# A change to a kernel

A Trainium2 kernel in Tile for eight cores. Each change is traced through the code before it is run; then its result is given, and at the end why.

## The inputs

From the reference program:

~~~python
kernel_name = 'mk_cond_resid_d2_seqx_r2_bfb44b'
_drawn_inputs = setup_float32
def setup_float32(seed: int=0):
    np.random.seed(seed)
    _w = jnp.asarray
    def _rec_inputs():
        import jax
        import jax.numpy as jnp
        _rk = jax.random.key(0)
        x = 7.22e-05 + 1 * jax.random.normal(jax.random.fold_in(_rk, 1), (16, 512, 1024), jnp.float32)
        _lenS = 512 - jax.random.randint(jax.random.fold_in(_rk, 7), (16,), 0, max(1, 512 // 4) + 1, jnp.int32)
        _lenS2 = 512 - jax.random.randint(jax.random.fold_in(_rk, 8), (16,), 0, max(1, 512 // 4) + 1, jnp.int32)
        cond_2048 = jax.random.bernoulli(jax.random.fold_in(_rk, 11), 0.5063, (16, 1024)).astype(jnp.float32)
        return (x, cond_2048)
    x, cond_2048 = _rec_inputs()
    def _L0_cond_setup():
        import jax, jax.numpy as jnp
        import numpy as np
        NH = 8
        NEG = -1e+30
        key = jax.random.key(0)
        k1, k2, k3, k4 = jax.random.split(key, 4)
        B, D, T = (4, 512, 1024)
        x = jax.random.normal(k1, (B, D, T), dtype=jnp.float32)
        mask = jax.random.randint(k2, (B, T), 0, 2).astype(jnp.float32)
        lim = float(np.sqrt(6.0 / (D + D)))
        Wq = jax.random.uniform(k3, (D, D), dtype=jnp.float32, minval=-lim, maxval=lim)
        Wo = jax.random.uniform(k4, (D, D), dtype=jnp.float32, minval=-lim, maxval=lim)
        return {'x': x, 'mask': mask, 'Wq': Wq, 'Wo': Wo}
    _L0_cond_all = _L0_cond_setup()
    _L0_cond_in = {k: v for k, v in _L0_cond_all.items() if k in ('Wq', 'Wo')}
    del _L0_cond_all
    def _L1_cond_setup():
        import jax, jax.numpy as jnp
        import numpy as np
        key = jax.random.key(0)
        k1, k2, k3 = jax.random.split(key, 3)
        B, L, D, K = (4, 2048, 1024, 4)
        x = jax.random.normal(k1, (B, L, D), dtype=jnp.float32)
        w = jax.random.normal(k2, (K, 1, D), dtype=jnp.float32) * 0.1
        b = jax.random.normal(k3, (D,), dtype=jnp.float32) * 0.1
        return {'x': x, 'w': w, 'b': b}
    _L1_cond_all = _L1_cond_setup()
    _L1_cond_in = {k: v for k, v in _L1_cond_all.items() if k in ('b',)}
    del _L1_cond_all
    return {'x': x, 'cond_2048': cond_2048, 'L0_cond_Wq': _L0_cond_in['Wq'], 'L0_cond_Wo': _L0_cond_in['Wo'], 'L1_cond_b': _L1_cond_in['b']}
def setup_float32(seed=0):
    import zlib
    import numpy as np
    out = dict(_drawn_inputs(seed))
    spreads = {}
    factors = {}
    for name, (base, spread) in spreads.items():
        noise = np.random.default_rng([zlib.crc32(name.encode()), seed]).standard_normal(out[name].shape)
        drawn = base * np.exp(spread * noise) if base else spread * noise
        out[name] = jnp.asarray(drawn.astype(out[name].dtype))
    for name, factor in factors.items():
        out[name] = (out[name] * factor).astype(out[name].dtype)
    return out
def setup_inputs():
    return {k: jnp.asarray(v).astype(jnp.bfloat16) for k, v in setup_float32(0).items()}
~~~

## The kernel

This version passes the check below. Lines that stand in the diff are not repeated here, as marked.

~~~python
from contextlib import ExitStack
import ml_dtypes
import numpy as np
from concourse import bass, mybir
from concourse.libnrt import CoreAddress, logical_to_physical_core_id
from concourse.replica_groups import get_dma_mask_from_physical
BF = mybir.dt.bfloat16
F32 = mybir.dt.float32
I32 = mybir.dt.uint32
ET = mybir.EngineType
ALU = mybir.AluOpType
ACTF = mybir.ActivationFunctionType
AX = mybir.AxisListType
D, T, NH, DK, K = 512, 1024, 8, 64, 16
NQ = 576
HQ = NQ // 2
WIN = 112
NW = 5
WROWS = [112, 112, 112, 112, 64]
N = 127
SHIFT = 40.0
def input_shard_spec():
    return {}
def _consts():
    f = np.arange(64)
    pos = np.concatenate([15 + np.arange(112), np.arange(15), [0]])
    ang = 2 * np.pi * np.outer(pos, f) / N
    FT = np.zeros((128, 128))
    FT[:, :64] = np.cos(ang)
    FT[:, 64:] = -np.sin(ang)
    FT[127, :] = 0
    FT[:, 64] = 0
    FT[127, 64] = 1
    m = 15 + np.arange(112)
    al = np.full(64, 2.0 / N)
    al[0] = 1.0 / N
    a2 = 2 * np.pi * np.outer(f, m) / N
    GA = np.concatenate([al[:, None] * np.cos(a2), -al[:, None] * np.sin(a2)], 0)
    GB = np.concatenate([-al[:, None] * np.sin(a2), -al[:, None] * np.cos(a2)], 0)
    GB[64, :] = 1.0
    lag = 15 - np.arange(16)
    a3 = 2 * np.pi * np.outer(lag, f) / N
    CW = np.zeros((18, 128))
    CW[:16, :64] = np.cos(a3)
    CW[:16, 64:] = np.cos(a3)
    CW[16, :] = 1.0
    CV = np.zeros((18, 128))
    CV[:16, :64] = -np.sin(a3)
    CV[:16, 64:] = -np.sin(a3)
    CV[:, 64] = 0
    CV[17, 64] = 1.0
# ... lines 52 to 137 stand in the diff
        nc.vector.tensor_scalar(gat[:], posf[:], float(NQ), -float(NQ), op0=ALU.min, op1=ALU.add)
        nc.vector.tensor_tensor(gat[:], gat[:], mbf, op=ALU.mult)
        nc.vector.tensor_scalar(gat[:], gat[:], float(NQ), None, op0=ALU.add)
        idxG = cp.tile([128, 16], I32, name="idxG")
        nc.vector.tensor_copy(idxG[:], gat[:])
        rone = cp.tile([128, 1], BF, name="rone")
# ... lines 144 to 302 stand in the diff
~~~

## The check

Each version is built for the chip and then run in the instruction-level simulator with its race detector on. The run must end, and the outputs must be finite and agree with the reference within bounds. A version can fail by a data race, a semaphore race, a deadlock, NaN or inf, wrong values, a read of memory that it has not written, or a refusal by the build. The simulator fills memory that was never written with NaN and refuses most reads of bytes that still belong to an earlier tile. Tile gives a tile its slot at its first write; tiles of one tag take their slots in the order in which the code first writes them, while other ready work may be reordered; a deadlock over slots is found when the kernel is built.

## Change 1, to the kernel above

~~~diff
--- before.py
+++ after.py
@@ -52,86 +52,83 @@
     ident = np.eye(128)
     ut = np.triu(np.ones((128, 128)), 1)
     ones = np.ones((128, 128))
-    pack = np.zeros((128, 128 * 6 + 112 * 2))
     parts = [FT, ident, ut, ones, np.pad(CW, ((0, 110), (0, 0))), np.pad(CV, ((0, 110), (0, 0))), GA, GB]
+    parts.append(np.arange(128)[:, None] * np.ones((1, 16)))
     pack = np.concatenate(parts, 1)
     return pack.astype(ml_dtypes.bfloat16)
 def kernel(tc, ins, outs):
     nc = tc.nc
     x, cond, Wq, Wo, bias = (ins[k] for k in ("x", "cond_2048", "L0_cond_Wq", "L0_cond_Wo", "L1_cond_b"))
     out = outs[0]
+    SYNC = lambda: mybir.DependencyInfo(mybir.DependencyClass.Sync, mybir.DependencyReason.DATA)
     with ExitStack() as es:
         cp = es.enter_context(tc.tile_pool(name="const", bufs=1))
         wk = es.enter_context(tc.tile_pool(name="work", bufs=2))
-        sm = es.enter_context(tc.tile_pool(name="small", bufs=4))
-        big = es.enter_context(tc.tile_pool(name="big", bufs=3, space=bass.MemoryType.PSUM))
-        gp = es.enter_context(tc.tile_pool(name="gp", bufs=2, space=bass.MemoryType.PSUM))
+        sm = es.enter_context(tc.tile_pool(name="small", bufs=3))
+        psS = es.enter_context(tc.tile_pool(name="psS", bufs=2, space=bass.MemoryType.PSUM))
+        psA = es.enter_context(tc.tile_pool(name="psA", bufs=2, space=bass.MemoryType.PSUM))
+        psF = es.enter_context(tc.tile_pool(name="psF", bufs=2, space=bass.MemoryType.PSUM))
         dr = es.enter_context(tc.tile_pool(name="dr", bufs=1, space=bass.MemoryType.DRAM))
         pid = nc.sync.partition_id()
+        pida = nc.scalar.partition_id()
+        NPK = 128 * 6 + 112 * 2 + 16
         wq_n = cp.tile([128, 4, 512], BF, name="wq_n")
+        pk = cp.tile([128, NPK], BF, name="pk")
+        mrow = cp.tile([16, 128], BF, name="mrow")
+        xs = [cp.tile([128, 4, T], BF, name=f"xs{b}") for b in range(2)]
+        xw = [cp.tile([128, NW, T], BF, name=f"xw{b}") for b in range(2)]
+        cb = cp.tile([32, T], BF, name="cb")
+        wow = cp.tile([128, NW, 512], BF, name="wow")
+        zt = cp.tile([128, 2340], BF, name="zt")
+        onec = nc.inline_tensor(np.ones((1, NW * T), dtype=ml_dtypes.bfloat16), name="ones_c")
+        qc = [nc.dram_tensor(f"qc{b}", [NQ, 520], BF) for b in range(2)]
+        fo = [dr.tile([NQ + 1, 640], BF, name=f"fo{b}") for b in range(2)]
+        nc.vector.memset(zt[:], 0.0)
+        nc.scalar.dma_start(out=pk[:], in_=nc.inline_tensor(_consts(), name="pack_c")[:, :])
         nc.sync.dma_start(out=wq_n[:], in_=Wq.rearrange("(o p) i -> p o i", p=128))
-        pk = cp.tile([128, 128 * 6 + 112 * 2], BF, name="pk")
-        nc.sync.dma_start(out=pk[:], in_=nc.inline_tensor(_consts(), name="pack_c")[:, :])
-        FT, IDN, UT, ONE, CW, CV = (pk[:, 128 * i:128 * (i + 1)] for i in range(6))
-        GA, GB = pk[:, 768:880], pk[:, 880:992]
-        msk = cp.tile([128, 2, 8], BF, name="msk")
-        with nc.allow_non_contiguous_dma("mask"):
-            nc.sync.dma_start(out=msk[:], in_=cond[bass.ds(pid * 2, 2), :].rearrange("b (tt p) -> p b tt", p=128))
-        xs = [None, None]
-        for b in range(2):
-            xs[b] = wk.tile([128, 4, T], BF, name="xs")
-        xw = [cp.tile([128, NW, T], BF, name=f"xw{b}") for b in range(2)]
+        nc.scalar.dma_start(out=mrow[:], in_=cond[bass.ds(pida * 2, 2), :].rearrange("b (tt p) -> (b tt) p", p=128))
         for h in range(2):
             nc.sync.dma_start(out=xs[0][:, 2 * h:2 * h + 2, :], in_=x[bass.ds(pid * 2, 1), 256 * h:256 * h + 256, :].rearrange("o (j p) t -> p (o j) t", p=128))
-        cb = cp.tile([32, T], BF, name="cb")
-        nc.vector.memset(cb[:], 1.0)
-        nc.sync.dma_start(out=cb[0:16, :], in_=cond[:, :])
-        nc.sync.dma_start(out=cb[17:18, :], in_=bias.rearrange("(o t) -> o t", o=1))
-        wow = cp.tile([128, NW, 512], BF, name="wow")
-        nc.gpsimd.memset(wow[:, 0, :], 0.0)
-        nc.gpsimd.memset(wow[:, 4, :], 0.0)
-        zt = cp.tile([128, 2340], BF, name="zt")
-        nc.gpsimd.memset(zt[:], 0.0)
-        qc = [dr.tile([NQ, 520], BF, name=f"qc{b}") for b in range(2)]
-        fo = [dr.tile([NQ + 1, 640], BF, name=f"fo{b}") for b in range(2)]
+        zf = []
         for b in range(2):
-            nc.sync.dma_start(out=qc[b][:, :].rearrange("n c -> (n c)").rearrange("(p f) -> p f", p=128), in_=zt[:])
+            zf.append(nc.scalar.dma_start(out=qc[b][:, :].rearrange("n c -> (n c)").rearrange("(p f) -> p f", p=128), in_=zt[:]))
         nc.sync.dma_start(out=xs[1][:], in_=x[bass.ds(pid * 2 + 1, 1), :, :].rearrange("o (j p) t -> p (o j) t", p=128))
-        nc.sync.dma_start(out=wow[0:112, 0:4, :], in_=Wo[0:448, :].rearrange("(i p) c -> p i c", p=112))
-        nc.sync.dma_start(out=wow[0:64, 4, :], in_=Wo[448:512, :])
-        for i in range(1, NW):
-            nc.sync.dma_start(out=wow[112:127, i, :], in_=Wo[112 * i - 15:112 * i, :])
+        FT, IDN, UT, ONE, CW, CV = (pk[:, 128 * i:128 * (i + 1)] for i in range(6))
+        GA, GB, PIX = pk[:, 768:880], pk[:, 880:992], pk[:, 992:1008]
+        qn = [cp.tile([128, 8, 4, 130], BF, name=f"qn{b}") for b in range(2)]
+        V = [cp.tile([128, 4, 4, 130], BF, name=f"V{b}") for b in range(2)]
+        V5 = [cp.tile([128, 2, 4, 130], BF, name=f"V5{b}") for b in range(2)]
+        qT = [cp.tile([128, 4, NQ], BF, name=f"qT{b}") for b in range(2)]
+        bd = [cp.tile([128, 4, 128], BF, name=f"bd{b}") for b in range(2)]
+        EB = [cp.tile([128, 2, 4, 640], BF, name=f"EB{i}") for i in range(2)]
+        E5 = [cp.tile([128, 640], BF, name=f"E5{i}") for i in range(2)]
         for b in range(2):
-            nc.gpsimd.memset(xw[b][:, 0, :], 0.0)
-            nc.gpsimd.memset(xw[b][:, 4, :], 0.0)
-            nc.gpsimd.memset(xw[b][96:128, :, :], 1.0)
-            nc.gpsimd.memset(xw[b][96:127, 0, :], 0.0)
-            xb = x[bass.ds(pid * 2 + b, 1), :, :]
-            nc.sync.dma_start(out=xw[b][0:112, 0:4, :], in_=xb[:, 0:448, :].rearrange("o (i p) c -> p (o i) c", p=112))
-            nc.sync.dma_start(out=xw[b][0:64, 4, :], in_=xb[:, 448:512, :].rearrange("o p c -> p (o c)"))
-            for i in range(1, NW):
-                nc.sync.dma_start(out=xw[b][112:127, i, :], in_=xb[:, 112 * i - 15:112 * i, :].rearrange("o p c -> p (o c)"))
+            nc.gpsimd.memset(qn[b][:, :, :, 0:1], 1.0)
+            nc.gpsimd.memset(qn[b][:, :, :, 129:130], 1.0)
         wqT = cp.tile([128, 4, 512], BF, name="wqT")
         for j in range(4):
-            pt = gp.tile([128, 512], BF, name="gpt", tag="gp")
+            pt = psF.tile([128, 512], BF, name="gpt", tag="f")
             for o in range(4):
                 nc.tensor.transpose(pt[:, 128 * o:128 * o + 128], wq_n[:, o, 128 * j:128 * j + 128], IDN)
             nc.any.tensor_copy(wqT[:, j, :], pt[:])
+        pmk = psA.tile([128, 16], BF, name="pmk", tag="a")
+        nc.tensor.transpose(pmk[:], mrow[:], IDN[0:16, 0:16])
         mb = cp.tile([128, 2, 8], BF, name="mb")
-        nc.vector.tensor_scalar(mb[:], msk[:], 1.0, None, op0=ALU.is_equal)
+        nc.vector.tensor_scalar(mb[:].rearrange("p b t -> p (b t)"), pmk[:], 1.0, None, op0=ALU.is_equal)
         mp = cp.tile([128, 2, 8], BF, name="mp")
         nc.vector.memset(mp[:, :, 0:1], 0.0)
         for tt in range(1, 8):
             nc.vector.tensor_tensor(mp[:, :, tt:tt + 1], mp[:, :, tt - 1:tt], mb[:, :, tt - 1:tt], op=ALU.add)
-        pp = gp.tile([128, 16], F32, name="pp", tag="gp")
+        pp = psA.tile([128, 16], F32, name="pp", tag="a")
         nc.tensor.matmul(pp[:], lhsT=UT, rhs=mb[:].rearrange("p b t -> p (b t)"), start=True, stop=False)
         nc.tensor.matmul(pp[:], lhsT=ONE, rhs=mp[:].rearrange("p b t -> p (b t)"), start=False, stop=True)
         mbf = mb[:].rearrange("p b t -> p (b t)")
         posf = cp.tile([128, 16], F32, name="posf")
         nc.vector.tensor_copy(posf[:], pp[:])
         inv = cp.tile([128, 16], F32, name="inv")
-        nc.vector.tensor_scalar(inv[:], mbf, -4096.0, 4096.0, op0=ALU.mult, op1=ALU.add)
-        nc.vector.tensor_tensor(inv[:], inv[:], posf[:], op=ALU.add)
+        nc.vector.scalar_tensor_tensor(inv[:], in0=posf[:], scalar=-4096.0, in1=PIX, op0=ALU.add, op1=ALU.subtract)
+        nc.vector.tensor_tensor(inv[:], inv[:], mbf, op=ALU.mult)
+        nc.vector.scalar_tensor_tensor(inv[:], in0=inv[:], scalar=4096.0, in1=PIX, op0=ALU.add, op1=ALU.add)
         idxS = cp.tile([128, 16], I32, name="idxS")
         nc.vector.tensor_copy(idxS[:], inv[:])
         gat = cp.tile([128, 16], F32, name="gat")
@@ -144,159 +141,308 @@
         nc.vector.memset(rone[:], 1.0 / T)
         nshift = cp.tile([128, 1], F32, name="nshift")
         nc.vector.memset(nshift[:], -SHIFT)
-        qn = [cp.tile([128, 8, 4, 130], BF, name=f"qn{b}") for b in range(2)]
-        V = [cp.tile([128, 4, 4, 130], BF, name=f"V{b}") for b in range(2)]
-        V5 = [cp.tile([128, 2, 4, 130], BF, name=f"V5{b}") for b in range(2)]
-        qT = [cp.tile([128, 4, NQ], BF, name=f"qT{b}") for b in range(2)]
-        bd = [cp.tile([128, 4, 128], BF, name=f"bd{b}") for b in range(2)]
         for b in range(2):
-            nc.gpsimd.memset(qn[b][:, :, :, 0:1], 1.0)
-            nc.gpsimd.memset(qn[b][:, :, :, 129:130], 1.0)
-            nc.gpsimd.memset(V5[b][:], 0.0)
-            nc.gpsimd.memset(bd[b][:], 0.0)
-        EB = [cp.tile([128, 2, 4, 640], BF, name=f"EB{i}") for i in range(2)]
-        E5 = [cp.tile([128, 640], BF, name=f"E5{i}") for i in range(2)]
-        for i in range(2):
-            nc.gpsimd.memset(EB[i][:, :, :, NQ:640], 1.0)
-            nc.gpsimd.memset(E5[i][:, NQ:640], 1.0)
+            nc.vector.memset(V5[b][64:128, 0], 0.0)
+            nc.vector.memset(V5[b][0:64, 1], 0.0)
+            nc.vector.memset(bd[b][:], 0.0)
         W2 = cp.tile([128, T], BF, name="W2")
         V2 = cp.tile([128, T], BF, name="V2")
         fwo = cp.tile([128, 4, 640], BF, name="fwo")
-        def conv_setup():
-            for c in range(2):
-                for (M, dst) in ((CW, W2), (CV, V2)):
-                    pw = gp.tile([128, 512], F32, name="pw", tag="gp")
-                    nc.tensor.matmul(pw[:], lhsT=M[0:18, :], rhs=cb[0:18, 512 * c:512 * c + 512], start=True, stop=True)
-                    nc.any.tensor_copy(dst[:, 512 * c:512 * c + 512], pw[:])
-            for j in range(4):
-                pw = big.tile([128, 2, 512], F32, name="pf", tag="big")
-                for i in range(NW):
-                    o = pw[:, i // 4, 128 * (i % 4):128 * (i % 4) + 128]
-                    nc.tensor.matmul(o, lhsT=wow[0:127, i, 128 * j:128 * j + 128], rhs=FT[0:127, :], start=True, stop=True)
-                nc.any.tensor_copy(fwo[:, j, 0:512], pw[:, 0, :])
-                nc.any.tensor_copy(fwo[:, j, 512:640], pw[:, 1, 0:128])
         ctxn = [cp.tile([128, 5, 512], BF, name=f"ctxn{b}") for b in range(2)]
         cT = [cp.tile([128, 5, 4, 128], BF, name=f"cT{b}") for b in range(2)]
+        def late_loads():
+            nc.vector.memset(cb[:], 1.0)
+            nc.vector.memset(wow[96:128, 0, :], 0.0)
+            nc.vector.memset(wow[64:128, 4, :], 0.0)
+            nc.sync.dma_start(out=cb[0:16, :], in_=cond[:, :])
+            nc.sync.dma_start(out=cb[17:18, :], in_=bias.rearrange("(o t) -> o t", o=1))
+            nc.sync.dma_start(out=wow[0:112, 0:4, :], in_=Wo[0:448, :].rearrange("(i p) c -> p i c", p=112))
+            nc.sync.dma_start(out=wow[0:64, 4, :], in_=Wo[448:512, :])
+            for i in range(1, NW):
+                nc.sync.dma_start(out=wow[112:127, i, :], in_=Wo[112 * i - 15:112 * i, :])
+            for i in range(2):
+                nc.vector.memset(EB[i][:, :, :, NQ:640], 1.0)
+                nc.vector.memset(E5[i][:, NQ:640], 1.0)
+        def late_xw(b):
+            nc.vector.memset(xw[b][96:128, 0, :], 0.0)
+            nc.vector.memset(xw[b][64:128, 4, :], 0.0)
+            xb = x[bass.ds(pid * 2 + b, 1), :, :]
+            nc.sync.dma_start(out=xw[b][0:112, 0:4, :], in_=xb[:, 0:448, :].rearrange("o (i p) c -> p (o i) c", p=112))
+            nc.sync.dma_start(out=xw[b][0:64, 4, :], in_=xb[:, 448:512, :].rearrange("o p c -> p (o c)"))
+            for i in range(1, NW):
+                nc.sync.dma_start(out=xw[b][112:127, i, :], in_=xb[:, 112 * i - 15:112 * i, :].rearrange("o p c -> p (o c)"))
+            nc.sync.dma_start(out=xw[b][127:128, :, :].rearrange("p i c -> p (i c)"), in_=onec[:, :])
         def qproj(b):
+            sc = []
             for tt in range(8):
-                pq = gp.tile([128, 512], F32, name="pq", tag="gp")
+                pq = psF.tile([128, 512], F32, name="pq", tag="f")
                 for j in range(4):
                     nc.tensor.matmul(pq[:], lhsT=xs[b][:, j, 128 * tt:128 * tt + 128], rhs=wqT[:, j, :], start=(j == 0), stop=(j == 3))
-                nc.vector.tensor_copy(qn[b][:, tt, :, 1:129], pq[:].rearrange("p (h d) -> p h d", h=4))
-                nc.gpsimd.indirect_dma_start(
+                if tt % 2:
+                    nc.scalar.copy(qn[b][:, tt, :, 1:129], pq[:].rearrange("p (h d) -> p h d", h=4))
+                else:
+                    nc.vector.tensor_copy(qn[b][:, tt, :, 1:129], pq[:].rearrange("p (h d) -> p h d", h=4))
+                s = nc.gpsimd.indirect_dma_start(
                     out=qc[b][:, :], out_offset=bass.IndirectOffsetOnAxis(ap=idxS[:, 8 * b + tt:8 * b + tt + 1], axis=0),
                     in_=qn[b][:, tt].rearrange("p h d -> p (h d)"), in_offset=None,
                     bounds_check=NQ - 1, oob_is_err=False)
-            nc.sync.dma_start(out=V[b][:].rearrange("p k h d -> p k (h d)"), in_=qc[b][0:512, :].rearrange("(k p) c -> p k c", p=128))
-            nc.sync.dma_start(out=V5[b][0:64, 0].rearrange("p h d -> p (h d)"), in_=qc[b][512:576, :])
-            nc.sync.dma_start(out=V5[b][64:128, 1].rearrange("p h d -> p (h d)"), in_=qc[b][512:576, :])
-            pm = gp.tile([128, 4], F32, name="pm", tag="gp")
-            for j in range(4):
-                for tt in range(8):
-                    nc.tensor.matmul(pm[:, j:j + 1], lhsT=qn[b][:, tt, j, 1:129], rhs=rone[:], start=(tt == 0), stop=(tt == 7))
-            nc.vector.tensor_copy(cT[b][:, 4, :, 64], pm[:])
+                for o in sc:
+                    tc.declare_no_dep(s.ins, o.ins, reason="distinct rows")
+                tc.add_manual_dep(s.ins, zf[b].ins.name, SYNC(), reason="after the zero fill")
+                sc.append(s)
+            for (o_, i_) in ((V[b][:].rearrange("p k h d -> p k (h d)"), qc[b][0:512, :].rearrange("(k p) c -> p k c", p=128)),
+                             (V5[b][0:64, 0].rearrange("p h d -> p (h d)"), qc[b][512:576, :]),
+                             (V5[b][64:128, 1].rearrange("p h d -> p (h d)"), qc[b][512:576, :])):
+                ld = nc.sync.dma_start(out=o_, in_=i_)
+                for s in sc:
+                    tc.add_manual_dep(ld.ins, s.ins.name, SYNC(), reason="all rows scattered")
+        def qtrans(b):
             for p in range(4):
-                pt = gp.tile([128, NQ], BF, name="pqt", tag="gp")
+                pt = psF.tile([128, NQ], BF, name="pqt", tag="f")
                 for k in range(4):
                     nc.tensor.transpose(pt[:, 128 * k:128 * k + 128], V[b][:, k, p, 1:129], IDN)
                 nc.tensor.transpose(pt[:, 512:576], V5[b][0:64, 0, p, 1:129], IDN[0:64, 0:64])
                 nc.vector.tensor_copy(qT[b][:, p, :], pt[:])
-                nc.gpsimd.tensor_copy(bd[b][0:64, p, 0:64], qT[b][0:64, p, 512:576])
-                nc.gpsimd.tensor_copy(bd[b][64:128, p, 64:128], qT[b][64:128, p, 512:576])
+                nc.vector.tensor_copy(bd[b][0:64, p, 0:64], pt[0:64, 512:576])
+                nc.vector.tensor_copy(bd[b][64:128, p, 64:128], pt[64:128, 512:576])
+                yield 300
+        def qmean(b):
+            pm = psF.tile([128, 4], F32, name="pm", tag="f")
+            for j in range(4):
+                for tt in range(8):
+                    nc.tensor.matmul(pm[:, j:j + 1], lhsT=qn[b][:, tt, j, 1:129], rhs=rone[:], start=(tt == 0), stop=(tt == 7))
+                yield 200
+            nc.vector.tensor_copy(cT[b][:, 4, :, 64], pm[:])
+        def conv_setup():
+            for c in range(2):
+                for (M, dst) in ((CW, W2), (CV, V2)):
+                    pw = psF.tile([128, 512], F32, name="pw", tag="f")
+                    nc.tensor.matmul(pw[:], lhsT=M[0:18, :], rhs=cb[0:18, 512 * c:512 * c + 512], start=True, stop=True)
+                    nc.vector.tensor_copy(dst[:, 512 * c:512 * c + 512], pw[:])
+                    yield 260
+            for i in range(NW):
+                pw = psF.tile([128, 4, 128], F32, name="pf", tag="f")
+                for j in range(4):
+                    nc.tensor.matmul(pw[:, j, :], lhsT=wow[0:127, i, 128 * j:128 * j + 128], rhs=FT[0:127, :], start=True, stop=True)
+                    if j % 2:
+                        yield 150
+                nc.vector.tensor_copy(fwo[:, :, 128 * i:128 * i + 128], pw[:])
         def attn(b):
+            def av(p):
+                eb, e5 = EB[p % 2], E5[p % 2]
+                for a in range(2):
+                    hd = 2 * p + a
+                    pa = psA.tile([128, 5, 65], F32, name="pa", tag="a")
+                    for qt in range(5):
+                        for kt in range(4):
+                            nc.tensor.matmul(pa[:, qt, :], lhsT=eb[:, a, kt, 128 * qt:128 * qt + 128], rhs=V[b][:, kt, p, 65 * a:65 * a + 65], start=(kt == 0), stop=False)
+                        nc.tensor.matmul(pa[:, qt, :], lhsT=e5[:, 128 * qt:128 * qt + 128], rhs=V5[b][:, a, p, 65 * a:65 * a + 65], start=False, stop=True)
+                        if qt == 4:
+                            rec = sm.tile([128, 5], F32, name="rec")
+                            nc.vector.reciprocal(rec[:], pa[:, :, 64 * a])
+                            nc.vector.tensor_tensor(ctxn[b][:, :, 64 * hd:64 * hd + 64], pa[:, :, 1 - a:65 - a], rec[:].unsqueeze(2).to_broadcast([128, 5, 64]), op=ALU.mult)
+                        yield
+            avg = iter(())
             for p in range(4):
                 eb, e5 = EB[p % 2], E5[p % 2]
                 for kt in range(4):
                     for h in range(2):
-                        ps = big.tile([128, 2, 512], F32, name="ps", tag="big")
+                        ps = psS.tile([128, 2, 512], F32, name="ps", tag="s")
                         for a in range(2):
                             r = slice(64 * a, 64 * a + 64)
                             nc.tensor.matmul(ps[:, a, 0:HQ], lhsT=qT[b][r, p, 128 * kt:128 * kt + 128], rhs=qT[b][r, p, HQ * h:HQ * h + HQ], start=True, stop=True)
                         nc.scalar.activation(eb[:, :, kt, HQ * h:HQ * h + HQ], ps[:, :, 0:HQ], ACTF.Exp, bias=nshift[:], scale=0.125)
-                ps = big.tile([128, 2, 512], F32, name="ps", tag="big")
-                for h in range(2):
-                    nc.tensor.matmul(ps[:, h, 0:HQ], lhsT=bd[b][:, p, :], rhs=qT[b][:, p, HQ * h:HQ * h + HQ], start=True, stop=True)
-                nc.scalar.activation(e5[:, 0:NQ].rearrange("p (h c) -> p h c", h=2), ps[:, :, 0:HQ], ACTF.Exp, bias=nshift[:], scale=0.125)
-                for a in range(2):
-                    hd = 2 * p + a
-                    pa = gp.tile([128, 5, 65], F32, name="pa", tag="gp")
-                    for qt in range(5):
-                        for kt in range(4):
-                            nc.tensor.matmul(pa[:, qt, :], lhsT=eb[:, a, kt, 128 * qt:128 * qt + 128], rhs=V[b][:, kt, p, 65 * a:65 * a + 65], start=(kt == 0), stop=False)
-                        nc.tensor.matmul(pa[:, qt, :], lhsT=e5[:, 128 * qt:128 * qt + 128], rhs=V5[b][:, a, p, 65 * a:65 * a + 65], start=False, stop=True)
-                    rec = sm.tile([128, 5], F32, name="rec")
-                    nc.vector.reciprocal(rec[:], pa[:, :, 64 * a])
-                    nc.vector.tensor_tensor(ctxn[b][:, :, 64 * hd:64 * hd + 64], pa[:, :, 1 - a:65 - a], rec[:].unsqueeze(2).to_broadcast([128, 5, 64]), op=ALU.mult)
-        def post(b):
+                    if kt == 3:
+                        for _ in avg:
+                            pass
+                        ps = psS.tile([128, 2, 512], F32, name="ps", tag="s")
+                        for h in range(2):
+                            nc.tensor.matmul(ps[:, h, 0:HQ], lhsT=bd[b][:, p, :], rhs=qT[b][:, p, HQ * h:HQ * h + HQ], start=True, stop=True)
+                        nc.scalar.activation(e5[:, 0:NQ].rearrange("p (h c) -> p h c", h=2), ps[:, :, 0:HQ], ACTF.Exp, bias=nshift[:], scale=0.125)
+                    else:
+                        for _ in range(3):
+                            next(avg, None)
+                    yield
+                avg = av(p)
+            for _ in avg:
+                yield
+        def post_a(b, tail):
+            eng = nc.scalar if tail else nc.sync
+            rows = [128, 128, 128, 128, 64]
+            def tr(qt):
+                pt = (psA if tail else psF).tile([128, 4, 128], BF, name="pct", tag="a" if tail else "f")
+                r = rows[qt]
+                for j in range(4):
+                    nc.tensor.transpose(pt[:, j, 0:r], ctxn[b][0:r, qt, 128 * j:128 * j + 128], IDN[0:r, 0:r])
+                nc.vector.tensor_copy(cT[b][:, qt, :, 0:r], pt[:, :, 0:r])
+            tr(0)
+            yield 300
             for qt in range(5):
-                rows = 128 if qt < 4 else 64
-                pt = gp.tile([128, 4, 128], BF, name="pct", tag="gp")
-                for j in range(4):
-                    nc.tensor.transpose(pt[:, j, 0:rows], ctxn[b][0:rows, qt, 128 * j:128 * j + 128], IDN[0:rows, 0:rows])
-                nc.vector.tensor_copy(cT[b][:, qt, :, 0:rows], pt[:, :, 0:rows])
+                if qt < 4:
+                    tr(qt + 1)
+                    yield 300
                 m = 128 if qt < 4 else 65
-                pf = big.tile([128, 2, 512], F32, name="pfo", tag="big")
+                fs = wk.tile([128, 640], BF, name="fs")
                 for hh in range(2):
+                    pf = psF.tile([128, 320], F32, name="pfo", tag="f")
                     for j in range(4):
-                        nc.tensor.matmul(pf[0:m, hh, 0:320], lhsT=cT[b][:, qt, j, 0:m], rhs=fwo[:, j, 320 * hh:320 * hh + 320], start=(j == 0), stop=(j == 3))
-                fs = wk.tile([128, 640], BF, name="fs")
-                nc.any.tensor_copy(fs[0:m, :].rearrange("p (h c) -> p h c", h=2), pf[0:m, :, 0:320])
-                nc.sync.dma_start(out=fo[b][128 * qt:128 * qt + m, :], in_=fs[0:m, :])
+                        nc.tensor.matmul(pf[0:m, :], lhsT=cT[b][:, qt, j, 0:m], rhs=fwo[:, j, 320 * hh:320 * hh + 320], start=(j == 0), stop=(j == 3))
+                    if hh == 0 and tail:
+                        nc.scalar.copy(fs[0:m, 320 * hh:320 * hh + 320], pf[0:m, :])
+                    else:
+                        nc.vector.tensor_copy(fs[0:m, 320 * hh:320 * hh + 320], pf[0:m, :])
+                    yield 600
+                eng.dma_start(out=fo[b][128 * qt:128 * qt + m, :], in_=fs[0:m, :])
+        def gathers(b):
             fg = [wk.tile([128, 640], BF, name=f"fg{tt}") for tt in range(8)]
             for tt in range(8):
                 nc.gpsimd.indirect_dma_start(
                     out=fg[tt][:], out_offset=None, in_=fo[b][:, :],
                     in_offset=bass.IndirectOffsetOnAxis(ap=idxG[:, 8 * b + tt:8 * b + tt + 1], axis=0),
                     bounds_check=NQ, oob_is_err=False)
-            ys = wk.tile([112, NW, T], BF, name="ys")
-            for c in range(2):
-                for i in range(NW):
-                    pz = gp.tile([128, 512], F32, name="pz", tag="gp")
-                    nc.tensor.matmul(pz[:], lhsT=FT, rhs=xw[b][:, i, 512 * c:512 * c + 512], start=True, stop=False)
+            return fg
+        def post_b(b, fg):
+            ysw = {}
+            def fwd(i, c):
+                pz = psF.tile([128, 512], F32, name="pz", tag="f")
+                nc.tensor.matmul(pz[:], lhsT=FT, rhs=xw[b][:, i, 512 * c:512 * c + 512], start=True, stop=False)
+                yield 260
+                for q in range(4):
+                    nc.tensor.matmul(pz[:, 128 * q:128 * q + 128], lhsT=fg[4 * c + q][:, 128 * i:128 * i + 128], rhs=IDN, start=False, stop=(q == 3))
+                z = sm.tile([128, 512], BF, name="z")
+                nc.scalar.copy(z[:], pz[:])
+                m1 = sm.tile([128, 512], BF, name="m1")
+                nc.vector.tensor_tensor(m1[:], z[:], W2[:, 512 * c:512 * c + 512], op=ALU.mult)
+                m2 = sm.tile([128, 512], BF, name="m2")
+                nc.vector.tensor_tensor(m2[:], z[:], V2[:, 512 * c:512 * c + 512], op=ALU.mult)
+                yield 260
+                return m1, m2
+            def inv_(i, c, m1, m2):
+                r = WROWS[i]
+                py = psF.tile([128, 512], F32, name="py", tag="f")
+                nc.tensor.matmul(py[0:r, :], lhsT=GA[:, 0:r], rhs=m1[:], start=True, stop=False)
+                yield 260
+                nc.tensor.matmul(py[0:r, :], lhsT=GB[:, 0:r], rhs=m2[:], start=False, stop=True)
+                if c == 0:
+                    ysw[i] = cp.tile([112, T], BF, name=f"ys{b}_{i}")
+                nc.vector.tensor_copy(ysw[i][0:r, 512 * c:512 * c + 512], py[0:r, :])
+                yield 260
+                if c == 1:
+                    exchange(b, i, ysw[i])
+            prev = None
+            for i in range(NW):
+                for c in range(2):
+                    m = yield from fwd(i, c)
+                    if prev:
+                        yield from inv_(*prev)
+                    prev = (i, c) + m
+            yield from inv_(*prev)
+        def post_b_tail(b, fg):
+            prev = None
+            def inv2(i, m1, m2):
+                r = WROWS[i]
+                ys = cp.tile([112, T], BF, name=f"ys{b}_{i}")
+                for c in range(2):
+                    pl, tg = ((psA, "a"), (psF, "f"))[c]
+                    py = pl.tile([128, 512], F32, name="py", tag=tg)
+                    nc.tensor.matmul(py[0:r, :], lhsT=GA[:, 0:r], rhs=m1[:, 512 * c:512 * c + 512], start=True, stop=False)
+                    nc.tensor.matmul(py[0:r, :], lhsT=GB[:, 0:r], rhs=m2[:, 512 * c:512 * c + 512], start=False, stop=True)
+                    if c == 0:
+                        nc.scalar.copy(ys[0:r, 0:512], py[0:r, :])
+                    else:
+                        nc.vector.tensor_copy(ys[0:r, 512:1024], py[0:r, :])
+                exchange(b, i, ys)
+            for i in range(NW):
+                pz = psS.tile([128, 2, 512], F32, name="pz2", tag="s")
+                for c in range(2):
+                    nc.tensor.matmul(pz[:, c, :], lhsT=FT, rhs=xw[b][:, i, 512 * c:512 * c + 512], start=True, stop=False)
+                for c in range(2):
                     for q in range(4):
-                        nc.tensor.matmul(pz[:, 128 * q:128 * q + 128], lhsT=fg[4 * c + q][:, 128 * i:128 * i + 128], rhs=IDN, start=False, stop=(q == 3))
-                    z = sm.tile([128, 512], BF, name="z")
-                    nc.scalar.copy(z[:], pz[:])
-                    m1 = sm.tile([128, 512], BF, name="m1")
-                    nc.vector.tensor_tensor(m1[:], z[:], W2[:, 512 * c:512 * c + 512], op=ALU.mult)
-                    m2 = sm.tile([128, 512], BF, name="m2")
-                    nc.vector.tensor_tensor(m2[:], z[:], V2[:, 512 * c:512 * c + 512], op=ALU.mult)
-                    r = WROWS[i]
-                    py = gp.tile([128, 512], F32, name="py", tag="gp")
-                    nc.tensor.matmul(py[0:r, :], lhsT=GA[:, 0:r], rhs=m1[:], start=True, stop=False)
-                    nc.tensor.matmul(py[0:r, :], lhsT=GB[:, 0:r], rhs=m2[:], start=False, stop=True)
-                    nc.any.tensor_copy(ys[0:r, i, 512 * c:512 * c + 512], py[0:r, :])
-            return ys
-        land = [nc.dram_tensor(f"land{b}", [8, D, T], BF) for b in range(2)]
-        def exchange(b, ys):
-            if True:
-                for arm in tc.SwitchCoreId([ET.Pool, ET.SP], n=128):
-                    r = arm.logical % 8
-                    if r == 0:
-                        me = arm.pa.phys
-                        tot = 0
-                        for q in range(1, 8):
-                            ph = logical_to_physical_core_id(arm.logical + q, arm.node_id_4)
-                            tot += 2 * bin(get_dma_mask_from_physical(ph, me)).count("1")
-                        cc.wait_entry_barrier(synchronizes=[land[b][:, :, :]])
-                        cc.wait_inc(cc.sems[b], tot, acquire=[land[b][:, :, :]])
-                        nc.sync.dma_start(out=out[b, 0:448, :].rearrange("(i p) t -> p i t", p=112), in_=ys[:, 0:4, :])
-                        nc.sync.dma_start(out=out[b, 448:512, :], in_=ys[0:64, 4, :])
-                        for q in range(1, 8):
-                            nc.sync.dma_start(out=out[2 * q + b].rearrange("(p j) t -> p (j t)", p=128), in_=land[b][q].rearrange("(p j) t -> p (j t)", p=128))
-                    else:
-                        peer = logical_to_physical_core_id(arm.logical - r, arm.node_id_4)
-                        ca = CoreAddress.from_physical(peer)
-                        mask = get_dma_mask_from_physical(arm.pa.phys, peer)
-                        cc.remote_dma(land[b][r, 0:448, :].rearrange("(i p) t -> p i t", p=112), ys[:, 0:4, :], remote_sem=cc.sems[b], pid=ca.pnc, routing_id=ca.rid, dma_engine_mask=mask)
-                        cc.remote_dma(land[b][r, 448:512, :], ys[0:64, 4, :], remote_sem=cc.sems[b], pid=ca.pnc, routing_id=ca.rid, dma_engine_mask=mask)
-        cc = es.enter_context(tc.collective(replica_groups=[list(range(8))], shared_outs=[land[0][:, :, :], land[1][:, :, :]], sems=2))
+                        nc.tensor.matmul(pz[:, c, 128 * q:128 * q + 128], lhsT=fg[4 * c + q][:, 128 * i:128 * i + 128], rhs=IDN, start=False, stop=(q == 3))
+                z = wk.tile([128, T], BF, name="z2")
+                nc.scalar.copy(z[:], pz[:].rearrange("p c f -> p (c f)"))
+                m1 = wk.tile([128, T], BF, name="m12")
+                nc.vector.tensor_tensor(m1[:], z[:], W2[:], op=ALU.mult)
+                m2 = wk.tile([128, T], BF, name="m22")
+                nc.vector.tensor_tensor(m2[:], z[:], V2[:], op=ALU.mult)
+                if prev:
+                    inv2(*prev)
+                prev = (i, m1, m2)
+            inv2(*prev)
+        land = [[nc.dram_tensor(f"land{b}_{i}", [8, WROWS[i], T], BF) for i in range(NW)] for b in range(2)]
+        def exchange(b, i, ys):
+            r0, rn, ld, sem = 112 * i, WROWS[i], land[b][i], cc.sems[NW * b + i]
+            for arm in tc.SwitchCoreId([ET.Pool, ET.SP], n=128):
+                r = arm.logical % 8
+                if r == 0:
+                    me = arm.pa.phys
+                    tot = 0
+                    for q in range(1, 8):
+                        ph = logical_to_physical_core_id(arm.logical + q, arm.node_id_4)
+                        tot += bin(get_dma_mask_from_physical(ph, me)).count("1")
+                    nc.sync.dma_start(out=out[b, r0:r0 + rn, :], in_=ys[0:rn, :])
+                    cc.wait_entry_barrier(synchronizes=[ld[:, :, :]])
+                    cc.wait_inc(sem, tot, acquire=[ld[:, :, :]])
+                    nc.sync.dma_start(out=out.rearrange("(q b) d t -> b d q t", b=2)[b, r0:r0 + rn, 1:8, :], in_=ld[1:8, :, :].rearrange("q d t -> d q t"))
+                else:
+                    peer = logical_to_physical_core_id(arm.logical - r, arm.node_id_4)
+                    ca = CoreAddress.from_physical(peer)
+                    mask = get_dma_mask_from_physical(arm.pa.phys, peer)
+                    cc.remote_dma(ld[r, :, :], ys[0:rn, :], remote_sem=sem, pid=ca.pnc, routing_id=ca.rid, dma_engine_mask=mask)
+        def drain(*gens):
+            for g in gens:
+                for _ in g:
+                    pass
+        def chain(*gens):
+            for g in gens:
+                yield from g
+        def weave(main, fill, budget, skip=0):
+            acc = 0.0
+            for k, _ in enumerate(main):
+                if k < skip:
+                    continue
+                acc += budget
+                while acc > 0:
+                    c = next(fill, None)
+                    if c is None:
+                        acc = 0.0
+                        break
+                    acc -= c
+        cc = es.enter_context(tc.collective(replica_groups=[list(range(8))], shared_outs=[l[:, :, :] for lb in land for l in lb], sems=2 * NW))
         qproj(0)
-        conv_setup()
-        attn(0)
+        late_loads()
         qproj(1)
-        ys0 = post(0)
-        exchange(0, ys0)
-        attn(1)
-        ys1 = post(1)
-        exchange(1, ys1)
+        late_xw(0)
+        drain(qtrans(0))
+        late_xw(1)
+        f = chain(conv_setup(), qmean(0), qmean(1), qtrans(1))
+        weave(attn(0), f, 500)
+        drain(f)
+        main = attn(1)
+        fa = post_a(0, False)
+        acc = 0.0
+        done = False
+        fb = None
+        wait = 0
+        for k, _ in enumerate(main):
+            budget = 2000
+            if not done:
+                while budget > 0:
+                    c = next(fa, None)
+                    if c is None:
+                        done = True
+                        fg0 = gathers(0)
+                        fb = post_b(0, fg0)
+                        wait = k + 5
+                        break
+                    budget -= c
+            elif k >= wait:
+                while budget > 0:
+                    c = next(fb, None)
+                    if c is None:
+                        break
+                    budget -= c
+        drain(post_a(1, True))
+        fg1 = gathers(1)
+        drain(fb)
+        post_b_tail(1, fg1)
~~~

### Trace

1. Hunks in order.
 - `_consts`: `PIX` appended, pack width 992 to 1008 columns; the dead `pack` line goes.
 - Pools: `sm` 4 to 3 bufs; PSUM `big`/`gp` become `psS`, `psA`, `psF`, 2 bufs each.
 - Loads: `mrow` replaces `msk`; `xs` moves from `wk` to `cp`; `qc` becomes `nc.dram_tensor`; the loads of `wow`, `xw` and `cb` move to `late_loads`/`late_xw`; `onec` fills row 127.
 - Index: `pmk` transpose, new `inv` formula.
 - `qproj`: manual dependencies around the scatters.
 - `qtrans`, `qmean`, `conv_setup`, `attn`, `post_a`, `post_b`: generators. `post_b_tail` adds `z2`, `m12`, `m22` in `wk`; `ys` becomes ten `cp` tiles.
 - `exchange`: one per (b, i), ten semaphores, ten `land` tensors.

2. Constants and index. The parts are 6·128 + 2·112 + 16 = 1008 columns, and `NPK` is 1008. `PIX` is 0..127, exact in bf16. For a masked-in token, (pos − 4096 − PIX)·1 + 4096 + PIX = pos; otherwise the result is 4096 + PIX, above the bound 575 and dropped. `mrow` row b·8+tt transposes to column b·8+tt of `pmk`, the order that `mb` uses. VectorE reads the bf16 PSUM tile, and each `scalar_tensor_tensor` has both tensors in SBUF. Values agree.

3. PSUM. `ps` and `pz2` are 2·512·4 = 4096 B, two banks, so `psS` takes 4. `pa` is 5·65·4 = 1300 B, one bank, so `psA` takes 2. The largest `psF` tile is 2048 B, so `psF` takes 2. The total is 8 of 8 banks.

4. Are accumulation groups broken by the yields? In `pa`, group qt=0 finishes its five matmuls before qt=1 starts with `start`; at a yield no group is open. `pz` is left open after its first matmul, but no other tile shares its bank while it lives. `py` is the same. `pw[:, j, :]` has single-matmul groups, so a later `start` clears only bits that nobody uses again. The Trainium skill's PSUM page says `first_mm` clears bits and not data, which closes this.

5. Scatter and reload of `qc`. Zero fill on the scalar queue, then scatters, then loads. Is anything ordered if a raw DRAM tensor is untracked? `tc.add_manual_dep(s.ins, zf[b].ins.name, SYNC(), ...)` holds each scatter for the fill, and `for s in sc: tc.add_manual_dep(ld.ins, s.ins.name, ...)` holds all three loads for all eight scatters. Scatters within one b go to distinct in-bound rows, so `declare_no_dep` drops no real conflict.

6. Memory written before it is read. `V5[b][64:128, 0]` and `[0:64, 1]` are zeroed, and the other halves take all 4·130 = 520 columns from `qc`. `wow` i=0: rows 0–111 loaded, 112–126 zero; i=4: 0–63 loaded, 64–111 zero, 112–126 loaded; the matmul takes rows 0–126. `xw` is the same, with row 127 from `onec`. `cb` row 16 stays 1. `EB` columns 576–639 are set in `late_loads`, before `attn(0)`. `bd` is zeroed and then receives its two blocks from `pt`. All are covered.

7. Attention pipeline. At p=0 `avg` is empty. At p=1, kt 0–2 take 3 steps each, 9 of 10, and kt=3 drains the remainder, so `EB[0]` is free of readers in code before p=2 rewrites it. At p=3 the last `av` is drained after the loop. `ctxn` gets all 8 heads. No buffer is overrun.

8. Slot deadlock? That is one `f` slot; `pf` tiles are copied out one after another through the other slot. Tail `pct` uses `psA`, idle by then. `m1`/`m2` have at most two generations live against 3 bufs; `m12` and `m22` two against 2. `fg` has two generations against 2. No cycle appears.

9. Exchange. One `remote_dma` per peer per (b, i), so `tot` loses its factor 2, correctly; each semaphore serves one wait. Output `[rn, 7, T]` matches `ld[1:8]` rearranged. Core 0 stalls SP and Pool there, but no printed line makes a peer wait for core 0's later work.

10. SBUF space, since `wk` gains three tags and `ys` and `xs` move. Bytes per partition in `cp`: `wq_n` 4096, `pk` 2016, `mrow` 256, `xs` 16384, `xw` 20480, `cb` 2048, `wow` 5120, `zt` 4680: 55080. `qn` 16640, `V` 8320, `V5` 4160, `qT` 9216, `bd` 2048: 95464. `EB` 20480, `E5` 2560, `wqT` 4096: 122600. `W2` and `V2` 4096, `fwo` 5120, `ctxn` 10240, `cT` 10240: 152296. Ten `ys{b}_{i}` of 2048: 172776. The small index tiles add about 400: 173176.

11. `wk`, 2 bufs: `fs` 2560, eight `fg` tags 20480, `z2`, `m12`, `m22` 12288: 35328. `sm`, 3 bufs: `z`, `m1`, `m2` 9216 and `rec` about 96: 9312. Total 173176 + 35328 + 9312 = 217816 B, about 212.7 KiB.

12. The limit. The Trainium skill's SBUF page gives 224 KiB active and about 208 KiB usable once the 16 KiB descriptor scratch is taken, 212992 B. The total is 4824 B over. Could the sum be inflated? Dropping every small tile removes under 500 B. Short tiles such as `cb` and `ys` still reserve their bytes on all partitions. Each tag has its own slots, and every `ys{b}_{i}` is a distinct name in a bufs=1 pool, so none overlap.

13. The same method on the passing version: `cp` about 136056, `wk` with `xs` 16384, `fs` 2560, `fg` 20480 and `ys` 20480 is 59904, `sm` at 4 bufs 12416; the sum is 208376 B, below 212992. So the method agrees with the known pass, and the growth of about 9.4 KB, mainly the 12288 B of tail tiles, crosses the line.

14. Weighing. Dataflow, PSUM, semaphores and slot order close on the printed lines. The space total exceeds the usable SBUF by 4824 B on every schedule, and it is met at build time, before any instruction runs. The remaining doubt is whether the builder's limit is exactly 208 KiB. The forecast is a refusal for lack of SBUF space.

Verdict before the run: the build refuses it (chance of passing: 27 in 100).

### Result

The version was refused by the build.

~~~text
ValueError: Not enough space for pool "small" with 9.09375 kb per partition, max_allocated=0 in MemoryType.SB. There was 4.15625 kb per partition left
Pool allocated at kernel.py:78
~~~

## Trying a fix

Steps 10 to 12 found this fault. Pool "small" is the printed `sm`: it needs 9.09375 kb and has 4.15625 kb left, so the build is 4.9375 kb, 5056 B, short. A repair must free that much; `xs` is dead before `ctxn` is first written.

~~~diff
--- before.py
+++ after.py
@@ -76,5 +76,5 @@
         pk = cp.tile([128, NPK], BF, name="pk")
         mrow = cp.tile([16, 128], BF, name="mrow")
-        xs = [cp.tile([128, 4, T], BF, name=f"xs{b}") for b in range(2)]
+        xs = [cp.tile([128, 4, T], BF, name=f"xs{b}", tag=f"xc{b}") for b in range(2)]
         xw = [cp.tile([128, NW, T], BF, name=f"xw{b}") for b in range(2)]
         cb = cp.tile([32, T], BF, name="cb")
@@ -149,5 +149,5 @@
         V2 = cp.tile([128, T], BF, name="V2")
         fwo = cp.tile([128, 4, 640], BF, name="fwo")
-        ctxn = [cp.tile([128, 5, 512], BF, name=f"ctxn{b}") for b in range(2)]
+        ctxn = [cp.tile([128, 5, 512], BF, name=f"ctxn{b}", tag=f"xc{b}") for b in range(2)]
         cT = [cp.tile([128, 5, 4, 128], BF, name=f"cT{b}") for b in range(2)]
         def late_loads():
~~~

Each `xc{b}` slot is 8192 B and also holds the 5120 B of `ctxn{b}`, so 10240 B are freed against 5056 B, leaving 5184 B. `qproj(b)` makes the last reads of `xs[b]` before `attn(b)` first writes `ctxn[b]`, so no slot cycle arises, and all eight heads rewrite every column later read. The main risk is a race or deadlock in the rewritten schedule and exchange that the refusal hid. Chance of passing: 72 in 100.

The patched version passed the check.

The run confirms that the two `xc{b}` tags free enough SBUF and that no second fault stood behind the refusal; it prints no space total and was not run on a chip. The patch cures the fault: the storage is really smaller. It keeps the whole change and gives up no overlap, since `attn(b)` already needs all of `qproj(b)` through the reload of `qc[b]`. `zt`, dead after the zero fill, is another candidate for sharing.

## Why change 1 failed

The builder gives each pool here the sum of its tags' sizes times its bufs, per partition, and refuses the first pool that no longer fits. The SBUF page's about 208 KiB usable fits that rule. Before the change these lines were protected by the smaller sum of step 13: `z`, `m1` and `m2` served the tail too, and no [128, T] tiles stood in `wk` for it.

On a chip. The build refuses this version, so no program exists and nothing reaches a chip.

The trace in hindsight. The forecast was right. Steps 10 to 13 decided it, and the message confirms that the space falls short. It does not print the builder's limit, so step 14's doubt whether that is exactly 208 KiB stays open, without effect on the verdict. Step 11 matches exactly for `sm`: 9312 B.

Step 12, "The total is 4824 B over": the shortfall is 5056 B. Of the 232 B between them, 48 B lie in the small index tiles, which come to 448 B when each is padded to 32 B and not to "about 400", and 24 B in the padding of `zt`. The other 160 B cannot be named from the print and may belong to the builder's limit.

Step 9, "Core 0 stalls SP and Pool there": false for `cc.wait_inc`, which by default executes nothing and holds no engine; later accesses to `ld` wait for the count. Here that access is the `nc.sync.dma_start` out of `ld` in the same arm, so SP waits at that store, and the count does not hold Pool. The verdict of steps 4 to 9 that dataflow, slots and semaphores hold is borne out by the patched version, which passed with only the slots of `ctxn` changed.

To carry over. When a change adds tags to a pool, raises its bufs or enlarges its tiles, add every tag's size times its bufs per partition over all SBUF pools that are open at the same time and compare with about 208 KiB. If it does not fit, check whether a tile that is dead by then can share a tag with a later one: the shared slot takes only the size of the larger of the two.
